# A change to a kernel

A Trainium2 kernel in raw Bass. Each change is traced through the code before it is run; then its result is given, and at the end why.

## The inputs

From the reference program:

~~~python
kernel_name = 'mk_decoder_preln_d1_seqx_r4_4d487b'
~~~

The reference program's inputs, by name, type and shape:

~~~text
x: float32 [8, 256, 256]
ctx_1024: float32 [8, 256, 256]
itok_SxS2_0_2016: int32 [256, 256]
L0_attn_Wq: float32 [256, 256]
L0_attn_Wk: float32 [256, 256]
L0_attn_Wv: float32 [256, 256]
L0_attn_Wo: float32 [256, 256]
L0_attn_gw: float32 [1, 16]
L0_attn_sw: float32 [1, 16]
L0_xattn_igate_w: float32 [8, 768]
L0_xattn_igate_b: float32 [8]
L0_xattn_fgate_w: float32 [8, 768]
L0_xattn_fgate_b: float32 [8]
L0_xattn_rpe: float32 [2017, 256]
L0_xattn_ln_w: float32 [256]
L0_xattn_ln_b: float32 [256]
L0_ffn_rn_g: float32 [256]
L0_ffn_rn_b: float32 [256]
L0_ffn_router_w: float32 [8, 256]
L0_ffn_router_b: float32 [8]
L0_ffn_ln_g: float32 [8, 256]
L0_ffn_ln_b: float32 [8, 256]
L0_ffn_w1: float32 [8, 256, 1024]
L0_ffn_b1: float32 [8, 1024]
L0_ffn_w2: float32 [8, 1024, 256]
L0_ffn_b2: float32 [8, 256]
~~~

## The kernel

This version passes the check below. Parts that the changes do not touch are left out, as marked.

~~~python
from contextlib import ExitStack
import numpy as np
import concourse.bass as bass
from concourse import mybir
from concourse.bass import ds
F32 = mybir.dt.float32
I32 = mybir.dt.int32
U32 = mybir.dt.uint32
ALU = mybir.AluOpType
ACT = mybir.ActivationFunctionType
AX = mybir.AxisListType.X
P = 128
B, S, D = 8, 256, 256
# ... lines 14 to 16 left out
E, I = 8, 1024
# ... lines 18 to 22 left out
C_ID, C_TRI, C_TRIREV, C_ONE, C_BLK = 0, 128, 256, 384, 512
# ... lines 24 to 27 left out
NT = 2 * B * S // P + E * (P - 1) // P
# ... lines 29 to 89 left out
def build(nc, x_d, ctx_d, ctxr_d, idx_d, cst_d, wqT_d, wkT_d, wvT_d, woT_d, wk_d, gw_d, sw_d, wg_d, gb_d,
          rpe_d, lnw_d, lnb_d, rng_d, rnb_d, rw_d, rb_d, lg_d, lb_d, w1_d, b1_d, w2_d, b2_d, out_d):
    ctx = ExitStack()
    with ctx:
# ... lines 94 to 116 left out
        ones = cst[:, C_ONE:C_ONE + P]
# ... lines 118 to 137 left out
        pswide = ctx.enter_context(nc.psum_tensor("ps", [P, 8 * 512], F32))
        psum = [pswide[:, k * 512:(k + 1) * 512] for k in range(8)]
        slots = sb("slots", [P, 2 * T], I32)
        tile_e = sb("tile_e", [P, NT], I32)
# ... lines 142 to 155 left out
        def bank(k, *shape):
            n = int(np.prod(shape))
            a = psum[k][:, 0:n]
            if len(shape) == 1:
                return a
            names = [f"d{j}" for j in range(len(shape))]
            return a.rearrange(f"p ({' '.join(names)}) -> p {' '.join(names)}", **dict(zip(names, shape)))
# ... lines 163 to 360 left out
        def tokens_tensor(pe):
# ... lines 362 to 377 left out
            def turn(dst, src, done):
# ... lines 379 to 381 left out
                mm.then_inc(done, 1)
# ... lines 383 to 407 left out
            def feature(b, o, w, done):
# ... lines 409 to 412 left out
                mm.then_inc(done, 1)
# ... lines 414 to 430 left out
            def cum(b):
# ... lines 432 to 435 left out
                pe.matmul(o[:, 1], ones, lgg[b % 2][:, 0:1, :].to_broadcast([P, NRC, HA]), start=False, stop=True) \
# ... lines 437 to 571 left out
        def tokens_scalar(act):
# ... lines 573 to 579 left out
            def inv_std(out, var, ready, n, done):
                act.wait_ge(ready, n)
                link(nc.scalar.activation(out, var, ACT.Ln, bias=eps_ap[:, 0:1]))
                nc.scalar.activation(out, out, ACT.Exp, scale=-0.5).then_inc(done, 1)
            def copy(out, src, full, n, done):
                act.wait_ge(full, n)
                nc.scalar.activation(out, src, ACT.Copy).then_inc(done, 1)
# ... lines 587 to 665 left out
        def tokens_vector(dve):
# ... lines 667 to 676 left out
            def stats(b, st, mv, done):
# ... lines 678 to 684 left out
                ins.then_inc(done, 1)
            def norm(b, dst, mv, rstd, ready, done):
                dve.wait_ge(ready, b + 1)
                for c in range(2):
                    ins = nc.vector.tensor_scalar(dst[:, c, :], X[:, 2 * b + c, :], mv[:, c, 0:1], rstd[:, c:c + 1],
                                                  ALU.subtract, ALU.mult)
                ins.then_inc(done, 1)
            def attended(b):
                dve.wait_ge(gct_r, b + 1)
                dve.wait_ge(av_d, NU * (b + 1))
                nc.vector.scalar_tensor_tensor(att, gcT, 1e-6, bank(4, KC, S), ALU.add, ALU.mult) \
                    .then_inc(att_r, 1)
            def masked(b, n):
# ... lines 698 to 702 left out
                nc.vector.tensor_tensor(am[n % 2], s, tri.unsqueeze(1).unsqueeze(1).to_broadcast([P, 4, 2, P]),
                                        ALU.mult).then_inc(am_r, 1)
            def residual(b):
                dve.wait_ge(out_full, b + 1)
                xt = X[:, 2 * b:2 * b + 2, :]
                nc.vector.tensor_tensor(xt, bank(6, 2, D), xt, ALU.add).then_inc(x1_r, 1)
                dve.wait_ge(x1_r, b + 1)
                stats(b, st2, mv2, mv2_r)
            def sigmoids(b):
                u = b % 2
                dve.wait_ge(eg_r, b + 1)
                link(nc.vector.tensor_scalar(eg[u], eg[u], 1.0, None, ALU.add))
                link(nc.vector.reciprocal(eg[u], eg[u]))
                nc.vector.tensor_scalar(coef[u], eg[u][:, :, 0:HA], 1e-6, None, ALU.max).then_inc(g_r, 1)
            def gated_values(b):
                u = b % 2
                dve.wait_ge(lg_r, b + 1)
                link(nc.vector.tensor_tensor(coef[u], vx[u][:, :, D + HA:D + 2 * HA], eg[u][:, :, HA:2 * HA], ALU.mult))
                dve.wait_ge(gc_r, b + 1)
                link(nc.vector.tensor_scalar(eg[u][:, :, 0:HA], gc[u], 1e-6, None, ALU.add))
                link(nc.vector.reciprocal(eg[u][:, :, 0:HA], eg[u][:, :, 0:HA]))
                link(nc.vector.tensor_tensor(coef[u], coef[u], eg[u][:, :, 0:HA], ALU.mult))
                if b >= 1:
                    dve.wait_ge(av_d, NU * b)
                for c in range(2):
                    ins = nc.vector.tensor_tensor(packed(v2[c]),
                                                  vx[u][:, c, 0:D].rearrange("p (a s e) -> p a s e", s=2, e=DA),
                                                  coef[u][:, c, :].rearrange("p (a s) -> p a s", s=2).unsqueeze(3)
                                                  .to_broadcast([P, HA // 2, 2, DA]), ALU.mult)
                ins.then_inc(vp_r, 1)
            def state(b):
                dve.wait_ge(st_full, b + 1)
                nc.vector.tensor_tensor(sm, bank(7, KC, P), blkm.unsqueeze(1).to_broadcast([P, KC, P]), ALU.mult) \
                    .then_inc(sm_r, 1)
            def gates(b):
                dve.wait_ge(gate_full, b + 1)
                for c in range(2):
                    o = GT[:, c, :, :, b:b + 1].rearrange("p g h o -> p (g h) o")
                    ins = nc.vector.tensor_tensor(o, bank(5 if b < B - 1 else 3, 2, NRG, 2 * HX)[:, c, 0, :].unsqueeze(2), gbias.unsqueeze(2), ALU.add)
                ins.then_inc(gate_r, 1)
            def add_lnb(b):
                dve.wait_ge(xn2_r, b + 1)
                xt = X[:, 2 * b:2 * b + 2, :]
                nc.vector.tensor_tensor(xt, xt, lnbb.unsqueeze(1).to_broadcast([P, 2, D]), ALU.add).then_inc(x_fin, 1)
            def first_queries(j, b0, b1):
                for out, src in query_sides(0, j):
                    n = out.shape[1]
                    ins = nc.vector.tensor_tensor(out[:, :, :, b0:b1], src[:, :, b0:b1].unsqueeze(2).to_broadcast([P, n, XC, b1 - b0]),
                                                  hm32.unsqueeze(1).unsqueeze(3).to_broadcast([P, n, XC, b1 - b0]), ALU.mult)
                return ins
            def clamp(out, src, full, n, done):
                dve.wait_ge(full, n)
                nc.vector.tensor_scalar(out, src, -30.0, 30.0, ALU.max, ALU.min).then_inc(done, 1)
# ... lines 756 to 762 left out
            nc.vector.tensor_scalar(swb, hm16, swc, None, ALU.mult).then_inc(w_ready, 1)
            dve.wait_ge(ch_v, 1)
            for k in range(KC):
                nc.vector.tensor_scalar(wvx[:, k, D + k * HC:D + (k + 1) * HC], hm16, gwc, None, ALU.mult)
# ... lines 767 to 769 left out
            nc.vector.tensor_tensor(wg6[:, 2:4, :], wg6[:, 2:4, :], wg6[:, 4:6, :], ALU.add).then_inc(w_ready, 1)
# ... lines 771 to 821 left out
        R = HX * B
        r_t, r_l, r_F, r_a = [E1[0:R, k * S:(k + 1) * S] for k in range(4)]
        r_ml, r_M = U[0:R, KH_W:KH_W + S], U[0:R, KH_W + S:KH_W + 2 * S]
        r_rev, r_one = U[0:R, KH_W + 2 * S:KH_W + 2 * S + P], ones[0:R, 0:1].to_broadcast([R, S])
# ... lines 826 to 1013 left out
        def mlstm_gpsimd(pool):
# ... lines 1015 to 1021 left out
            def weighted(b):
                pool.wait_ge(hn_r, b + 1)
                h = hn[b % 2].rearrange("p c h d -> p c (h d)")
                nc.gpsimd.tensor_tensor(h, h, lnwb.unsqueeze(1).to_broadcast([P, 2, D]), ALU.mult).then_inc(w_r, 1)
            def residual(b):
# ... lines 1027 to 1029 left out
                nc.gpsimd.tensor_tensor(xt, xt, h, ALU.add).then_inc(x2_r, 1)
            def router_weights():
                for k in range(KC):
                    nc.gpsimd.tensor_scalar(rnbb[:, k, :], ones, rnbc[:, k:k + 1], None, ALU.mult)
                    ins = nc.gpsimd.tensor_scalar(rwp[:, k, :], rwT[:, k, :], rngc[:, k:k + 1], None, ALU.mult)
                ins.then_inc(f_w, 1)
            def third_rows():
# ... lines 1037 to 1039 left out
                for c in range(2):
                    ins = nc.gpsimd.tensor_scalar(hid[b][:, c, :], X[:, 2 * b + c, :], fmv[b][:, c, 0:1],
                                                  frs[b][:, c:c + 1], ALU.subtract, ALU.mult)
# ... lines 1043 to 1053 left out
            nc.gpsimd.tensor_scalar(lnwb, lnwb, 1.0, None, ALU.add).then_inc(w_one, 1)
# ... lines 1055 to 1282 left out
        def mlstm_vector(dve):
            link = Chain(dve, m_ch)
            def add(u):
# ... lines 1286 to 1291 left out
                nc.vector.tensor_tensor(tt[u % 2][:, :, 0:S].rearrange("p h (a s) -> p h a s", a=2),
                                        s[:, :, 0:S].rearrange("p h (a s) -> p h a s", a=2),
                                        KHf[:, :, hs4, b, 1:PITCH].rearrange("p a h s -> p h a s"), ALU.add)
                nc.vector.tensor_tensor(tt[u % 2][:, :, S:S + P], s[:, :, S:S + P], KHf[:, 0, hs4, b, P - 1::-1], ALU.add) \
                    .then_inc(add_r, 1)
            def weigh(u):
                dve.wait_ge(add_r, u + 1)
                dve.wait_ge(D_r, u + 1)
                nc.vector.tensor_tensor(Dm[u % ND], tt[u % 2], Dm[u % ND], ALU.mult).then_inc(c_r, 1)
            def spread(b):
# ... lines 1302 to 1305 left out
                link(nc.vector.tensor_reduce(out=var[u].rearrange("p c h -> p (c h)"),
                                             in_=sq.rearrange("p c h d -> p (c h) d"), op=ALU.add, axis=AX))
                nc.vector.scalar_tensor_tensor(var[u], var[u], 1.0 / DX, nrm[u], ALU.mult, ALU.add).then_inc(var_r, 1)
            def scale(b):
# ... lines 1310 to 1313 left out
                nc.vector.tensor_tensor(hn[u], hs[u][:, :, :, 0:DX], inv[u].unsqueeze(3).to_broadcast([P, 2, HX, DX]),
                                        ALU.mult).then_inc(hn_r, 1)
# ... lines 1316 to 1331 left out
            def hidden_rows(b):
                dve.wait_ge(frs_r, b + 1)
                for c in range(2):
                    ins = nc.vector.tensor_scalar(hid[b][:, c, :], X[:, 2 * b + c, :], fmv[b][:, c, 0:1],
                                                  frs[b][:, c:c + 1], ALU.subtract, ALU.mult)
                ins.then_inc(hid_r, 1)
            def add_bias(b):
                dve.wait_ge(lg_full, b + 1)
                nc.vector.tensor_tensor(LG[:, 2 * b:2 * b + 2, :], bank(7 - b % 2, 2, NRP, E)[:, :, 0, :],
                                        rbb.unsqueeze(1).to_broadcast([P, 2, E]), ALU.add).then_inc(lg_cp, 1)
# ... lines 1342 to 1344 left out
            for u in range(NUNIT):
                add(u)
# ... lines 1347 to 1366 left out
            nc.vector.tensor_tensor(rbb, bank(6, E), rbb, ALU.add).then_inc(f_rs, 1)
# ... lines 1368 to 1387 left out
        def experts():
            cl = Carve(PET[:, :, :].rearrange("p a b -> p (a b)"), kept)
            posh = QT[:, :, :, :].rearrange("p j b (i n) -> p b j i n", n=P)
            open_, start, rounded, drop = cw(NT, E), cw(E + 1), cw(E), cw(E)
            tile_f = cw(NT)
            b1c = [cw(I // P) for _ in range(2)]
            tok_f, wgt = cw(NT), cw(NT)
            slot_1, tile_h, pos = cw(2 * T), cw(2 * T), cw(2 * T)
            top, at_e = cl(T, E), cl(T, E).bitcast(U32)
            OH, hit = cl(2, T, E), cl(2, T, E)
            picked, ahead = cl(E, T + 1), cl(E, T + 1)
            slot_of = cl(E, T)
            M2, PR, row_v = cl(T), cl(T), cl(2, 2 * T)
            val, pair_w = row_v[:, 0], row_v[:, 1]
            total = cl(E)
            pool_pad = cw(8)
            f_ch, f_df, f_ex, f_pk, f_ps = sem("f_ch"), sem("f_df"), sem("f_ex"), sem("f_pk"), sem("f_ps")
            in_tile, wts_r, pos_r, filled_full, tok_r = (
                sem("in_tile"), sem("wts_r"), sem("pos_r"), sem("filled_full"), sem("tok_r"))
            b2_ld = sem("b2_ld")
            pos_ok, pos_a, f_abs = sem("pos_ok"), sem("pos_a"), sem("f_abs")
            opened = sem("opened")
            NI = I // P
            cg = Carve(RING, 22 * D)
            z_in = [cg(D) for _ in range(2)]
            hT = [cg(KC, P) for _ in range(2)]
            gel = [cg(NI, P) for _ in range(2)]
            ysb = [cg(D) for _ in range(2)]
            b2bc = cg(E, D)
            NPL = 3
            load = RING[:, 0:NPL * 2 * T * NT].rearrange("p (a k n) -> p a k n", a=NPL, n=NT)
            w1c = [QT[:, u].rearrange("p b s -> p (b s)").rearrange("p (k c n) -> p k c n", k=KC, n=P) for u in range(2)]
            tok, tokg = slots[:, 0:2], slots[:, 2:4]
            Z_full, h_r, w1_v, w1_a, U_full, gel_r, Y_full, y_r, put, tokg_r = counters = [
                sem(n) for n in ("Z_full", "h_r", "w1_v", "w1_a", "U_full", "gel_r", "Y_full", "y_r", "put", "tokg_r")]
            z_ld, y_b, scat = sems("z_ld"), sem("y_b"), sem("scat")
            NPOS = 4
            on_scalar = (2, 3, 6, 7)
            def done(m):
                return m + 3
            def each_tile(eng, step, ahead=0):
                pairs = (NT - 3) // 2
                with eng.Fori(0, pairs) as i:
                    for u in range(2):
                        step(2 * i + u, u, i)
                for n in range(2 * pairs, NT):
                    step(n, n % 2, n // 2)
            def live(n):
                return not isinstance(n, int) or n < NT
            def one(n):
                return ds(n, 1)
            def w1_of(e, k):
                return w1s[:, k, :, one(e)].rearrange("p c o n -> p c (o n)")
            def experts_sync(sp):
                sp.wait_ge(z_st[0], 16 * (B // 2))
                sp.wait_ge(z_st[1], 16 * (B // 2 + 1))
                sp.dma_start(out_d[0:B * S].rearrange("(t p) d -> p t d", p=P), X[:, :, :]).then_inc(f_st, 16)
                sp.dma_start(out_d[B * S:B * S + P], X[:, 0]).then_inc(f_st, 16)
                sp.wait_ge(Z_full, done(1))
                sp.dma_start(b2bc.rearrange("p e d -> p (e d)"), b2_d.rearrange("e d -> (e d)").partition_broadcast(P)) \
                    .then_inc(b2_ld, 16)
                sp.wait_ge(w1_ld, 16 * (3 + 2 * E))
                sp.wait_ge(w2_ld, 16 * E)
                sp.wait_ge(b2_ld, 16)
                sp.wait_ge(f_st, 32)
                sp.wait_ge(scat, 16 * NT)
            def experts_gpsimd(pool):
                def fetch(u):
                    pool.indirect_dma_start(out=z_in[u], out_offset=None, in_=z_dram,
                                            in_offset=bass.IndirectOffsetOnAxis(ap=tokg[:, u:u + 1], axis=0)) \
                        .then_inc(z_ld[u], 16)
                pool.wait_ge(z_st[0], 16 * (B // 2))
                pool.wait_ge(z_st[1], 16 * (B // 2 + 1))
                pool.wait_ge(tok_r, 1)
                fetch(0)
                fetch(1)
                pool.wait_ge(tokg_r, 3)
                fetch(0)
                pool.wait_ge(f_st, 32)
                def step(n, u, i):
                    if live(n + 3):
# ... lines 1469 to 1482 stand in the diff
                    for _ in range(n):
                        pe.matmul(bank(3, 512), ident, X[:, 0:2, :].rearrange("p t d -> p (t d)"), start=True, stop=True)
                pe.matmul(bank(2, 2, NT), ident, cst[:, C_PAD:C_PAD + 2].unsqueeze(2).to_broadcast([P, 2, NT]), start=True, stop=False)
                pe.wait_ge(f_pk, 1)
                pe.matmul(bank(0, E, T), tri, picked[:, :, 1:T + 1], start=True, stop=False)
                pe.wait_ge(f_pk, 2)
                pe.matmul(bank(1, E), ones, total, start=True, stop=True).then_inc(f_ps, 1)
                pe.wait_ge(f_pk, 3)
                pe.matmul(bank(0, E, T), ones, ahead[:, :, 0:T], start=False, stop=True).then_inc(f_ps, 1)
                keep_going(3)
                for k in range(2 * T):
                    c = k // NPOS
                    if k % NPOS == 0:
                        pe.wait_ge(wts_r, c + 1)
                        if c in on_scalar:
                            pe.wait_ge(pos_a, on_scalar.index(c) + 1)
                        else:
                            pe.wait_ge(pos_r, len([i for i in range(c) if i not in on_scalar]) + 1)
                    mm = pe.matmul(bank(2, 2, NT), posh[:, c, k // 2 % 2, k % 2, :], load[:, 1:NPL, k, :],
                                   start=False, stop=(k == 2 * T - 1))
                mm.then_inc(filled_full, 1)
                keep_going(6)
                def turn_z(n, u, i):
                    pe.wait_ge(z_ld[u], 16 * (i + 1))
                    pe.wait_ge(h_r, done(n - 1))
                    for k in range(KC):
                        mm = pe.transpose(bank(0, 2, KC, P)[:, u, k], z_in[u][:, k * P:(k + 1) * P], ident)
                    mm.then_inc(Z_full, 1)
                def up(n, u, i):
                    pe.wait_ge(w1_v, done(n))
                    pe.wait_ge(w1_a, done(n))
                    pe.wait_ge(h_r, done(n))
                    pe.wait_ge(gel_r, done(n - 2))
                    for c in range(NI):
                        for k in range(KC):
                            mm = pe.matmul(bank(1 + 2 * u + c // 4, 4, P)[:, c % 4], w1c[u][:, k, c],
                                           hT[u][:, k, :], start=(k == 0), stop=(k == KC - 1))
# ... lines 1520 to 1528 stand in the diff
                turn_z(0, 0, 0)
                keep_going(1)
                turn_z(1, 1, 0)
                up(0, 0, 0)
                pe.wait_ge(w2_ld, 16 * E)
                def step(n, u, i):
                    e = pe.value_load(tile_e[0:1, one(n)], min_val=0, max_val=E - 1)
                    if live(n + 1):
                        up(n + 1, 1 - u, i + u)
                    if live(n + 2):
                        turn_z(n + 2, u, i + 1)
                    down(n, u, i, e)
                each_tile(pe, step)
            def experts_scalar(act):
                act.wait_ge(f_df, 1)
                nc.scalar.activation(M2, M2, ACT.Exp).then_inc(f_ex, 1)
                act.wait_ge(z_st[0], 16 * (B // 2))
                act.wait_ge(pos_ok, 1)
                for h, c in enumerate(on_scalar):
                    if c == on_scalar[2]:
                        act.wait_ge(z_st[1], 16 * (B // 2 + 1))
                    for i in range(NPOS):
                        k = c * NPOS + i
                        ins = nc.scalar.activation(posh[:, c, i // 2, i % 2], in_tile_at, ACT.Abs, scale=-1.0, bias=pos[:, k:k + 1])
                    ins.then_inc(f_abs, 1)
                    act.wait_ge(f_abs, h + 1)
                    at = QT[:, :, c, :]
                    nc.scalar.activation(at, at, ACT.Relu, scale=-1.0, bias=ones[:, 0:1]).then_inc(pos_a, 1)
                def weights(n, u, i):
                    e = act.value_load(tile_e[0:1, one(n)], min_val=0, max_val=E - 1)
                    act.wait_ge(U_full, done(n - 2))
                    nc.scalar.activation(w1c[u][:, 1], w1_of(e, 1), ACT.Copy) \
                        .then_inc(w1_a, 1)
                act.preload_act_table(ACT.Gelu)
                act.wait_ge(w1_ld, 16 * (3 + 2 * E))
                act.wait_ge(tok_r, 1)
                weights(0, 0, 0)
                weights(1, 1, 0)
                def step(n, u, i):
                    act.wait_ge(U_full, done(n))
                    act.wait_ge(Y_full, done(n - 2))
                    for c in range(NI):
                        ins = nc.scalar.activation(gel[u][:, c, :], bank(1 + 2 * u + c // 4, 4, P)[:, c % 4], ACT.Gelu,
                                                   bias=b1c[u][:, c:c + 1])
                    ins.then_inc(gel_r, 1)
                    if live(n + 2):
                        weights(n + 2, u, i + 1)
                each_tile(act, step)
            def experts_vector(dve, add_bias):
                link = Chain(dve, f_ch)
                iota = cst[:, C_IOTA:C_IOTA + E].unsqueeze(1).unsqueeze(1)
                def top_two(b0, b1):
                    dve.wait_ge(lg_cp, b1)
                    for t in range(2 * b0, 2 * b1):
                        ins = nc.vector.max(top[:, t], LG[:, t])
                    link(ins)
                    for t in range(2 * b0, 2 * b1):
                        ins = nc.vector.max_index(at_e[:, t], top[:, t], LG[:, t])
                    return ins
                def one_hot_experts(t0, t1):
                    n = t1 - t0
                    return nc.vector.tensor_tensor(OH[:, :, t0:t1], iota.to_broadcast([P, 2, n, E]),
                                                   at_e[:, t0:t1, 0:2].rearrange("p t k -> p k t").unsqueeze(3)
                                                   .to_broadcast([P, 2, n, E]), ALU.is_equal)
                def pick(t0, t1):
                    return nc.vector.tensor_tensor(picked[:, :, t0 + 1:t1 + 1].rearrange("p e t -> p t e"),
                                                   OH[:, 0, t0:t1], OH[:, 1, t0:t1], ALU.add)
                nc.vector.memset(picked[:, :, 0:1], 0.0)
                nc.vector.memset(start[:, 0:1], 0.0)
                nc.vector.memset(drop, -HIGH)
                top_two(0, 2)
                add_bias(4)
                top_two(2, 4)
                add_bias(5)
                top_two(4, 6)
                add_bias(6)
                link(top_two(6, 7))
                link(one_hot_experts(0, T - 2))
                add_bias(7)
                pick(0, T - 2)
# ... lines 1609 to 1612 left out
                nc.vector.tensor_reduce(out=total, in_=picked[:, :, 1:T + 1], op=ALU.add, axis=AX).then_inc(f_pk, 1)
                nc.vector.tensor_tensor_scan(ahead.rearrange("p e t -> p (e t)"), cst[:, C_RESET:C_RESET + E * (T + 1)],
                                             picked.rearrange("p e t -> p (e t)"), 0.0, ALU.mult, ALU.add).then_inc(f_pk, 1)
                nc.vector.tensor_tensor(M2, top[:, :, 1], top[:, :, 0], ALU.subtract).then_inc(f_df, 1)
                dve.wait_ge(f_ps, 1)
                link(nc.vector.tensor_scalar(rounded, bank(1, E), (P - 1) / 2, HIGH, ALU.add, ALU.add))
                nc.vector.tensor_tensor_scan(start[:, 1:E + 1], drop, rounded, 0.0, ALU.add, ALU.add).then_inc(in_tile, 1)
                dve.wait_ge(f_ex, 1)
                nc.vector.tensor_scalar(PR, M2, 1.0, None, ALU.add).then_inc(f_ex, 1)
                dve.wait_ge(in_tile, 1)
                dve.wait_ge(f_ps, 2)
                link(nc.vector.tensor_tensor(slot_of, bank(0, E, T), start[:, 0:E].unsqueeze(2).to_broadcast([P, E, T]), ALU.add))
                nc.vector.tensor_tensor(hit, OH, slot_of.rearrange("p e t -> p t e").unsqueeze(1).to_broadcast([P, 2, T, E]),
                                        ALU.mult).then_inc(in_tile, 1)
# ... lines 1627 to 1629 left out
                link(nc.vector.tensor_reduce(out=slot_1.rearrange("p (k t) -> p k t", k=2), in_=hit, op=ALU.add, axis=AX))
                nc.vector.tensor_scalar(tile_h, slot_1, -(P + 1) / 2, HIGH, ALU.add, ALU.add).then_inc(in_tile, 1)
                dve.wait_ge(f_ex, 3)
                nc.vector.tensor_tensor(pair_w[:, T:2 * T], M2, pair_w[:, 0:T], ALU.mult).then_inc(f_ex, 1)
                dve.wait_ge(in_tile, 3)
                def of(c, n=1):
                    return slice(c * NPOS, (c + n) * NPOS)
                def open_tiles(c, n=1):
                    nc.vector.tensor_tensor(load[:, 0, of(c, n)], first_high.unsqueeze(1).to_broadcast([P, n * NPOS, NT]),
                                            tile_h[:, of(c, n)].unsqueeze(2).to_broadcast([P, n * NPOS, NT]), ALU.is_equal) \
                        .then_inc(opened, 1)
                def planes(c, n=1):
                    nc.vector.tensor_tensor(load[:, 1:NPL, of(c, n)], load[:, 0:1, of(c, n)].to_broadcast([P, 2, n * NPOS, NT]),
                                            row_v[:, :, of(c, n)].unsqueeze(3).to_broadcast([P, 2, n * NPOS, NT]), ALU.mult) \
                        .then_inc(wts_r, n)
                def one_hot(c):
                    nc.vector.tensor_tensor(posh[:, c], in_tile_at.unsqueeze(1).unsqueeze(1).to_broadcast([P, 2, 2, P]),
                                            pos[:, of(c)].rearrange("p (j i) -> p j i", j=2).unsqueeze(3).to_broadcast([P, 2, 2, P]),
                                            ALU.is_equal).then_inc(pos_r, 1)
                nc.vector.scalar_tensor_tensor(pos, tile_h, HIGH, slot_1, ALU.subtract, ALU.subtract).then_inc(pos_ok, 1)
                open_tiles(0)
                dve.wait_ge(pos_ok, 1)
                nc.vector.tensor_tensor(val, tok_id, pos, ALU.add).then_inc(pos_ok, 1)
                dve.wait_ge(z_st[0], 16 * (B // 2))
                one_hot(0)
                dve.wait_ge(f_ex, 4)
                dve.wait_ge(pos_ok, 2)
                dve.wait_ge(opened, 1)
                planes(0)
                open_tiles(1)
                one_hot(1)
                dve.wait_ge(opened, 2)
                planes(1)
                open_tiles(2, 2)
                dve.wait_ge(opened, 3)
                planes(2, 2)
                open_tiles(4)
                dve.wait_ge(z_st[1], 16 * (B // 2 + 1))
                one_hot(4)
                dve.wait_ge(opened, 4)
                planes(4)
                open_tiles(5)
                one_hot(5)
                dve.wait_ge(opened, 5)
                planes(5)
                open_tiles(6, 2)
                dve.wait_ge(opened, 6)
                planes(6, 2)
                link(nc.vector.tensor_tensor(open_, start[:, 1:E + 1].unsqueeze(1).to_broadcast([P, NT, E]),
                                             first_slot.unsqueeze(2).to_broadcast([P, NT, E]), ALU.is_le))
                link(nc.vector.tensor_reduce(out=tile_f, in_=open_, op=ALU.add, axis=AX))
                link(nc.vector.tensor_scalar(tile_e[:, :], tile_f, float(E - 1), None, ALU.min))
                dve.wait_ge(filled_full, 1)
                found = bank(2, 2, NT)
                nc.vector.tensor_copy(tokg, found[:, 0, 0:2]).then_inc(tok_r, 1)
                nc.vector.tensor_copy(tok_f, found[:, 0])
                link(nc.vector.tensor_copy(wgt, found[:, 1]))
                def weights(n, u, i):
                    e = dve.value_load(tile_e[0:1, one(n)], min_val=0, max_val=E - 1)
                    dve.wait_ge(U_full, done(n - 2))
                    nc.vector.tensor_scalar(w1c[u][:, 0], w1_of(e, 0), 1.0, None,
                                            ALU.mult)
                    dve.wait_ge(gel_r, done(n - 2))
                    nc.vector.tensor_scalar(b1c[u], b1s[:, one(e), :].rearrange("p o n -> p (o n)"), 1.0, None,
                                            ALU.mult).then_inc(w1_v, 1)
                def hidden(n, u, i):
                    e = dve.value_load(tile_e[0:1, one(n)], min_val=0, max_val=E - 1)
                    dve.wait_ge(Z_full, done(n))
                    dve.wait_ge(U_full, done(n - 2))
                    for k in range(KC):
                        ins = nc.vector.tensor_scalar(hT[u][:, k, :], bank(0, 2, KC, P)[:, u, k],
                                                      lgs[:, one(e), k], lbs[:, one(e), k], ALU.mult, ALU.add)
                    ins.then_inc(h_r, 1)
                def fetch_index(n, u):
                    nc.vector.tensor_scalar(tokg[:, u:u + 1], tok_f[:, one(n)], 0.0, None, ALU.add).then_inc(tokg_r, 1)
                dve.wait_ge(w1_ld, 16 * (3 + 2 * E))
                for n in range(2):
                    weights(n, n, 0)
                for n in range(2):
                    hidden(n, n, 0)
                fetch_index(2, 0)
                dve.wait_ge(b2_ld, 16)
                def step(n, u, i):
# ... lines 1713 to 1728 stand in the diff
        with nc.Block(no_gpsimd_drain=True) as block:
            @block.sync
            def _(sp):
                tokens_sync(sp)
                sp.wait_ge(r_M_r, 1)
                sp.dma_start(m_dram, r_M).then_inc(r_dma, 16)
                sp.wait_ge(turned, (NFIRST - 1) // 2 + 1)
                sp.dma_start(X[:, 0:NKEPT, :], kept_dram).then_inc(x_ld, 16)
                sp.wait_ge(r_dma, 16)
                mlstm_sync(sp)
                experts_sync(sp)
            @block.gpsimd
            def _(pool):
                rest = tokens_gpsimd(pool)
                for i, n in enumerate(rest):
                    evenly = NTURNED + 1 + i * (NPAIR - LEAD - NTURNED) // len(rest)
                    if n < NFIRST:
                        pool.wait_ge(x_st, 16 * ((n - NFULL) // 2 + 1))
                        pool.wait_ge(turned, min(evenly, n // 2 - LEAD))
                    else:
                        pool.wait_ge(turned, max(last_in(n) // 2 + 1, min(evenly, n // 2 - LEAD)))
                    gather(pool, n)
                mlstm_gpsimd(pool)
                experts_gpsimd(pool)
            @block.tensor
            def _(pe):
                tokens_tensor(pe)
                def products(q):
                    pe.wait_ge(pet_r[q % 2], q // 2 + 1)
                    g = 2 * q // GRP
                    if 2 * q % GRP == 0 and g >= 2:
                        pe.wait_ge(kh_cp[g % 2], g // 2 - (1 if g >= NMIX + 2 and g % 2 == 0 else 0))
                    pet = PET[:, q % NPT, :].rearrange("p (n j m) -> p n j m", n=2, j=KC)
                    for n in tiles(q):
                        k = piece_of(n)
                        if n == piece_start(k):
                            pe.wait_ge(q_v, k + 1)
                            pe.wait_ge(q_a, k + 1)
                        for j in range(KC):
                            if n >= P:
                                r = min(4, GRP - n % GRP)
                                o = single(g)[:, j * XC * B:(j + 1) * XC * B, n % GRP:n % GRP + r].rearrange("p x n -> p n x")
                                rhs = QB[(k - NPA) % 2][:, n - piece_start(k), j].rearrange("p h b -> p (h b)") \
                                    .unsqueeze(1).to_broadcast([P, r, XC * B])
                            else:
                                r = min(2, GRP - n % GRP)
                                o = mixed(g)[:, j, :, :, n % GRP:n % GRP + r].rearrange("p t x n -> p n t x")
                                rhs = QA[:, n % (NQP * QP), j].rearrange("p t h b -> p t (h b)").unsqueeze(1) \
                                    .to_broadcast([P, r, 2, XC * B])
                            mm = pe.matmul(o, pet[:, n % 2, j, :], rhs, start=True, stop=True, skip_group_check=True)
                    if q in MARKS:
                        mm.then_inc(prod, 1)
                products(0)
                pe.wait_ge(gate_r, B)
                for g in range(2):
                    for c in range(2):
                        mm = pe.transpose(bank(3, 2, 2, P)[0:R, g, c, :], GT[:, c, g].rearrange("p h b -> p (h b)"), ident)
                mm.then_inc(r_full, 1)
                for p in range(1, NTURNED - TLEAD):
                    products(p)
                for q in range(NTURNED, NPAIR + TLEAD):
                    products(q - TLEAD)
                    if q < NPAIR:
                        turn_pair(pe, q)
                    if q == NPAIR:
                        mlstm_tensor(pe, "turned")
                    if q == Q_TURN:
                        pe.wait_ge(r_am, 1)
                        o = bank(3, 4, R)
                        pe.transpose(o[:, 0], r_a[:, 0:P], ident[0:R, 0:R])
                        pe.transpose(o[:, 1], r_rev, ident[0:R, 0:R]).then_inc(r_tt, 1)
                        pe.transpose(o[:, 2], r_ml[:, 0:P], ident[0:R, 0:R])
                        pe.transpose(o[:, 3], r_ml[:, P:S], ident[0:R, 0:R]).then_inc(r_tt, 1)
                mlstm_tensor(pe)
                experts_tensor(pe)
            @block.scalar
            def _(act):
                tokens_scalar(act)
                def query_part(k, part):
                    if part == 0:
# ... lines 1809 to 1817 left out
                def log_sigmoid():
# ... lines 1819 to 1824 left out
                    nc.scalar.activation(r_l, r_l, ACT.Ln, bias=ones[0:R, 0:1]).then_inc(r_ln, 1)
# ... lines 1826 to 1861 left out
            def _(dve):
                tokens_vector(dve)
                def query_part(k, part):
# ... lines 1865 to 1874 left out
                    ins = nc.vector.tensor_tensor(out[:, at], src[:, at].unsqueeze(2).to_broadcast([P, w, XC, B]),
                                                  hm32.unsqueeze(1).unsqueeze(3).to_broadcast([P, w, XC, B]), ALU.mult)
# ... lines 1877 to 1890 left out
                for q in range(NAHEAD, 4 * NGRP + LAG + 1):
# ... lines 1892 to 1895 left out
                    if q == Q_CHAIN:
# ... lines 1897 to 1899 left out
                        link(nc.vector.tensor_tensor_scan(r_F, r_one, r_t, 0.0, ALU.mult, ALU.add))
# ... lines 1901 to 1903 left out
                        nc.vector.tensor_tensor(r_ml, r_F, r_M, ALU.add)
# ... lines 1905 to 1942 left out
~~~

## The check

Each version is built for the chip and then run in the instruction-level simulator with its race detector on. The run must end, and the outputs must be finite and agree with the reference within bounds. A version can fail by a data race, a semaphore race, a deadlock, NaN or inf, wrong values, a read of memory that it has not written, or a refusal by the build. The simulator fills memory that was never written with NaN and refuses most reads of bytes that still belong to an earlier tile.

## Change 1, to the kernel above

~~~diff
--- before.py
+++ after.py
@@ -1469,14 +1469,17 @@
                         pool.wait_ge(tokg_r, n + 4)
                         nc.gpsimd.tensor_tensor(pool_pad[:, 4 + u:5 + u], ones[:, 0:1], ones[:, 1:2], ALU.mult)
                         fetch(1 - u)
+                    if not live(n + 1):
+                        pool.wait_ge(scat, 16 * n)
                     pool.wait_ge(y_r, done(n))
                     nc.gpsimd.tensor_tensor(pool_pad[:, 2 * u:2 * u + 1], ones[:, 0:1], ones[:, 1:2], ALU.mult)
                     pool.indirect_dma_start(out=out_d, out_offset=bass.IndirectOffsetOnAxis(ap=tok[:, u:u + 1], axis=0),
                                             in_=ysb[u], in_offset=None, bounds_check=B * S + P - 1, oob_is_err=True,
                                             compute_op=ALU.add).then_inc(scat, 16)
-                    pool.wait_ge(scat, 16 * (n + 1))
-                    nc.gpsimd.tensor_tensor(pool_pad[:, 2 * u + 1:2 * u + 2], ones[:, 0:1], ones[:, 1:2], ALU.mult) \
-                        .then_inc(put, 1)
+                    if live(n + 2):
+                        pool.wait_ge(scat, 16 * (n + 1))
+                        nc.gpsimd.tensor_tensor(pool_pad[:, 2 * u + 1:2 * u + 2], ones[:, 0:1], ones[:, 1:2], ALU.mult) \
+                            .then_inc(put, 1)
                 each_tile(pool, step)
             def experts_tensor(pe):
                 def keep_going(n):
@@ -1520,9 +1523,9 @@
                     mm.then_inc(U_full, 1)
                 def down(n, u, i, e):
                     pe.wait_ge(gel_r, done(n))
-                    pe.wait_ge(y_r, done(n - 1))
+                    pe.wait_ge(y_r, done(n - 2))
                     for c in range(NI):
-                        mm = pe.matmul(bank(7, 2, D)[:, u], gel[u][:, c, :],
+                        mm = pe.matmul(bank(6 + u, D), gel[u][:, c, :],
                                        w2s[:, one(e), c, :].rearrange("p o n -> p (o n)"),
                                        start=(c == 0), stop=(c == NI - 1))
                     mm.then_inc(Y_full, 1)
@@ -1713,16 +1716,17 @@
                     if live(n + 2):
                         weights(n + 2, u, i + 1)
                         hidden(n + 2, u, i + 1)
+                    e = dve.value_load(tile_e[0:1, one(n)], min_val=0, max_val=E - 1)
+                    dve.wait_ge(put, done(n - 2))
                     if live(n + 3):
                         fetch_index(n + 3, 1 - u)
-                    e = dve.value_load(tile_e[0:1, one(n)], min_val=0, max_val=E - 1)
-                    dve.wait_ge(put, done(n - 1))
                     nc.vector.tensor_scalar(tok[:, u:u + 1], tok_f[:, one(n)], 0.0, None, ALU.add)
+                    nc.vector.tensor_scalar(ysb[u], b2bc[:, one(e), :].rearrange("p o n -> p (o n)"), wgt[:, one(n)], None,
+                                            ALU.mult).then_inc(y_b, 1)
                     dve.wait_ge(Y_full, done(n))
-                    nc.vector.tensor_tensor(ysb[u], bank(7, 2, D)[:, u], b2bc[:, one(e), :].rearrange("p o n -> p (o n)"),
-                                            ALU.add).then_inc(y_b, 1)
                     dve.wait_ge(y_b, n + 1)
-                    nc.vector.tensor_scalar(ysb[u], ysb[u], wgt[:, one(n)], None, ALU.mult).then_inc(y_r, 1)
+                    nc.vector.scalar_tensor_tensor(ysb[u], bank(6 + u, D), wgt[:, one(n)], ysb[u], ALU.mult, ALU.add) \
+                        .then_inc(y_r, 1)
                 each_tile(dve, step)
             return counters, (experts_sync, experts_gpsimd, experts_tensor, experts_scalar, experts_vector)
         counters, (experts_sync, experts_gpsimd, experts_tensor, experts_scalar, experts_vector) = experts()
~~~

### Trace

1. Hunks, in order.
 - Pool `step`: adds `if not live(n + 1): pool.wait_ge(scat, 16 * n)` before the scatter, and puts the wait on `scat`, the pad write and the `put` increment under `if live(n + 2)`.
 - PE `down`: the wait becomes `y_r, done(n - 2)`, and the output moves from `bank(7, 2, D)[:, u]` to `bank(6 + u, D)`.
 - DVE `step`: `value_load` and the `put` wait move above `fetch_index`, and the wait becomes `done(n - 2)`. `ysb[u]` is first b2*wgt (increments `y_b`), then a `scalar_tensor_tensor` adds Y*wgt (increments `y_r`).

2. Constants. NT = 2*8*256//128 + 8*127//128 = 32 + 7 = 39. `pairs` = (39-3)//2 = 18, so the loop covers n = 0..35 and the static trips are n = 36, 37, 38. `done(m)` is m+3. The old code waited for `put` and `y_r` at `done(-1)` = 2 on the first trip, before any increment of that trip, so the members of `counters` start at 2. The preset itself is in left-out lines, but `tokg_r >= 3` for the first `fetch_index` fits it. `y_b` and `scat` are not in that list and start at 0.

3. `put` count. In the loop n is symbolic, so `live` is true and every trip increments. At n = 36, live(38) is true; at 37 and 38 it is false. Increments come from n = 0..36, 37 of them, ending at 39. DVE waits: n = 0 for 1, n = 1 for 2, n = 2 for 3 (pool trip 0), n = 20 for 21 (trip 18), n = 38 for done(36) = 39. The last wait equals the last value, so no missing increment is awaited.

4. Are the accumulating scatters still one at a time? The Trainium skill, DMA page, warns that an accumulate beside another access of the same bytes loses additions, and that two DMAs sharing a semaphore can fill one another's count. For n <= 36 each scatter is followed by `scat >= 16 * (n + 1)`. Trip 37 starts with scatter 36 fully counted (592), issues, and does not wait. Trip 38 has live(39) false, so it waits for 16*38 = 608 before issuing. Only one scatter is ever in flight, and 608 can be met only by scatter 37. SP ends on `scat, 16 * NT` = 624. Ordered.

5. `ysb[u]` and `tok[:, u]` reuse. At trip n DVE overwrites what scatter n-2 reads. It waits `put >= done(n-2)`, whose increment follows the pool's wait `scat >= 16*(n-1)`, so scatter n-2 has landed. At n = 38 slot 0 is rewritten while scatter 37 may be in flight, but that one uses `tok[:, 1]` and `ysb[1]`. At n = 37 done(35) covers slot 1. The reads of these bytes are complete before the writes.

6. First write of `ysb`, now earlier than `Y_full`. RING offsets: z_in 0..512, hT ..1024, gel ..3072, ysb 3072..3584, b2bc 3584..5632. `load` takes 3*32*39 = 3744 words (T = 16), so it covers ysb. Can the early write hit `load` while PE reads it? DVE passed `dve.wait_ge(filled_full, 1)` before `step`, and that increment is on the last matmul that reads `load`. `b2bc` is ready by `dve.wait_ge(b2_ld, 16)`, and `wgt` was written under `link`. All sources are written beforehand.

7. PSUM banks. `up` uses 1+2u+c//4: banks 1, 2 for u = 0 and 3, 4 for u = 1. `turn_z` uses 0. Outputs are now 6 for even n, 7 for odd n, 256 of 512 columns. down(n) waits for `y_r` done(n-2), carried by the `scalar_tensor_tensor` that reads bank 6+u at trip n-2. While DVE reads trip n-1's bank, PE writes the other one, so the two engines use different banks, which the skill's PSUM page allows. `start=(c == 0)` clears only its own bank, and no other open group lies there.

8. Latest DVE readers of bank 6 before this: `add_bias(b)` reads bank 7 - b%2, thus 6 for odd b, and the `rbb` addition reads `bank(6, E)`. down(0) waits `gel_r >= 3`, which needs `U_full`, which needs `w1_v` from DVE's `weights(0)`, long after `add_bias(7)` on the strict-FIFO DVE queue. Bank 7 is reached at down(1), later still. No stale reader remains.

9. `fetch_index(n + 3, 1 - u)` behind the `put` wait. It overwrites `tokg[:, 1-u]`, which fetch n+1 read. `hidden(n + 2)` just before waits `Z_full >= done(n+2)`; `turn_z(n+1)` precedes that on PE and waited on its `z_ld`. Hence fetch n+1 is complete. At 36..38 it is skipped by `live`.

10. Does the moved wait make a cycle? Pool trip n waits `tokg_r >= n+4`, given by DVE trip n after `put` of pool trip n-2, already past. DVE trip n needs `Z_full` of n+2; its fetch is issued at the front of pool trip n-1, before that trip's `y_r` wait, on an index written in DVE trip n-1. PE reaches `turn_z(n+2)` after down(n-1), which needs `y_r` of n-3 only. ACT trip n needs `U_full` n and `Y_full` n-2. DVE then waits `Y_full` n, whose down(n) needs `gel_r` n and `y_r` n-2. Every chain of dependencies leads back to earlier work of the waiting engine. Trips 37 and 38 behave alike with their shorter pool tail. No cycle.

11. Same-engine hazard on `ysb[u]`: the skill says DVE's drain does not make a read-after-write safe. `y_b` is incremented by the first write, and `dve.wait_ge(y_b, n + 1)` stands before the second: values 1, 21, 39 at n = 0, 20, 38. The `tok` write precedes both, and the pool's `y_r` wait follows on an in-order queue.

12. Operands and arithmetic. `scalar_tensor_tensor(out, in0, scalar, in1, op0, op1)` matches the form used for `att`. It has one PSUM input, one SBUF input, and a [P, 1] fp32 scalar; the one-PSUM-input limit is kept. All start at partition 0. The result is Y*w + b2*w, equal to the old (Y+b2)*w up to rounding. In-place out and in1 use the same pattern. A register-held scalar column is already used with `tensor_scalar`; the skill states no bar for this instruction.

13. Pool pads: slots 2u are written at 36 and 38, and between them stand trip 36's `put` increment, which DVE waits for at trip 38, and the pool's wait for DVE's `y_r` of that trip; 37 uses another column. No data depends on them.

14. Weighing: no fault was found. The riskiest access is the last pair of scatters into `out_d`, closed by `pool.wait_ge(scat, 16 * n)` at n = 38, with the early `ysb` write closed by `put, done(n - 2)`. The forecast is a pass; the remaining doubt is the preset in left-out lines and the register-addressed scalar.

Verdict before the run: it passes the check (chance of passing: 88 in 100).

### Result

The version passed the check. It also gave the right result on a Trainium2 chip.

## Why change 1 passed

A near version failed with a data race:

~~~text
PsumBankConflict: PSUM bank conflict (core 0): PE WRITE(ps) and the earlier DVE READ(ps) both use PSUM bank 7, partitions 0-31, and nothing orders them: the earlier instruction is DVE instruction #690 and engine PE is only synchronized with DVE instructions through #687.
[cut]
~~~

From that version to this one:

~~~diff
--- before.py
+++ after.py
@@ -1526,5 +1526,5 @@
                     pe.wait_ge(y_r, done(n - 2))
                     for c in range(NI):
-                        mm = pe.matmul(bank(7, 2, D)[:, u], gel[u][:, c, :],
+                        mm = pe.matmul(bank(6 + u, D), gel[u][:, c, :],
                                        w2s[:, one(e), c, :].rearrange("p o n -> p (o n)"),
                                        start=(c == 0), stop=(c == NI - 1))
@@ -1717,8 +1717,8 @@
                         weights(n + 2, u, i + 1)
                         hidden(n + 2, u, i + 1)
+                    e = dve.value_load(tile_e[0:1, one(n)], min_val=0, max_val=E - 1)
+                    dve.wait_ge(put, done(n - 2))
                     if live(n + 3):
                         fetch_index(n + 3, 1 - u)
-                    e = dve.value_load(tile_e[0:1, one(n)], min_val=0, max_val=E - 1)
-                    dve.wait_ge(put, done(n - 2))
                     nc.vector.tensor_scalar(tok[:, u:u + 1], tok_f[:, one(n)], 0.0, None, ALU.add)
                     nc.vector.tensor_scalar(ysb[u], b2bc[:, one(e), :].rearrange("p o n -> p (o n)"), wgt[:, one(n)], None,
@@ -1726,5 +1726,5 @@
                     dve.wait_ge(Y_full, done(n))
                     dve.wait_ge(y_b, n + 1)
-                    nc.vector.scalar_tensor_tensor(ysb[u], bank(7, 2, D)[:, u], wgt[:, one(n)], ysb[u], ALU.mult, ALU.add) \
+                    nc.vector.scalar_tensor_tensor(ysb[u], bank(6 + u, D), wgt[:, one(n)], ysb[u], ALU.mult, ALU.add) \
                         .then_inc(y_r, 1)
                 each_tile(dve, step)
~~~

The place most easily broken is the Y bank. The change lets PE run one tile further ahead: `pe.wait_ge(y_r, done(n - 2))` proves only that DVE has finished with tile n-2. DVE may therefore still be reading tile n-1's product while PE writes tile n.

What keeps this right is `bank(6 + u, D)` in both `down` and `scalar_tensor_tensor`. Tiles n-1 and n lie in different banks, and the wait on n-2 covers the bank that is reused.

The near version had the same loosened wait but kept `bank(7, 2, D)[:, u]`. Its two halves are disjoint columns of one bank. Its run reported PE WRITE against the earlier DVE READ in bank 7, partitions 0-31, with PE synchronized only through DVE #687 and not #690. That read is likely the `scalar_tensor_tensor` of the tile before the one PE writes; the message does not name the line.

The deciding rule comes from the message and the PSUM page: two engines must be ordered per bank and quadrant, whatever the columns. In the kernel before the change, `bank(7, 2, D)[:, u]` was safe because `pe.wait_ge(y_r, done(n - 1))` ordered every read first. The moved `put` wait does not touch this conflict. The near version on a chip: not run.

The trace in hindsight. Step 7 decided it: it paired the loosened `y_r` wait with the two banks and found PE and DVE on different ones. Step 8 cleared the earlier users of banks 6 and 7.

Step 10 is false in "which needs `y_r` of n-3 only": down(n-1) also waits `gel_r` at done(n-1). That wait leads to ACT and closes no cycle, so the finding stands. The other counts hold: 39 tiles, `put` ending at 39, `scat` at 592, 608 and 624.

Step 2 inferred the preset of 2 from the old first-trip waits, because the lines that set it are left out, and step 6 used T = 16, whose definition is also left out. The result settles the two doubts in step 14: the preset allows the run to end, and the register-addressed scalar is accepted by `scalar_tensor_tensor`.

To carry over. When a wait before a matmul is loosened from the previous tile to the one before it, check that the two tiles' PSUM outputs lie in different banks, because separate columns of one bank still conflict between PE and DVE.
